# A change to a kernel

A Trainium2 kernel in raw Bass. Each change is traced through the code before it is run; then its result is given, and at the end why.

## The inputs

From the reference program:

~~~python
kernel_name = 'mk_seq_postln_d1_jaxref_r8_39c5bf'
~~~

The reference program's inputs, by name, type and shape:

~~~text
L0_attn_x: float32 [16, 256, 128]
L0_attn_Wg: float32 [128, 128]
L0_attn_bg: float32 [128]
L0_attn_Wv: float32 [128, 128]
L0_attn_bv: float32 [128]
L0_attn_Wo: float32 [128, 128]
L0_attn_bo: float32 [128]
L0_ffn_w_gate: float32 [352, 128]
L0_ffn_w_up: float32 [352, 128]
L0_ffn_w_down: float32 [128, 352]
~~~

## The kernel

This version passes the check below. Parts that the changes do not touch are left out, as marked.

~~~python
from contextlib import ExitStack
import concourse.bass as bass
from concourse import mybir
F32 = mybir.dt.float32
BF16 = mybir.dt.bfloat16
F16 = mybir.dt.float16
I32 = mybir.dt.int32
ALU = mybir.AluOpType
ACT = mybir.ActivationFunctionType
AX = mybir.AxisListType
P = 128
B, T, D = 16, 256, 128
NT = T // P
H = 16
HD = D // H
I = 352
QB = 16
XB = D // QB
HB = I // QB
KC = [(0, 128), (128, 128), (256, 96)]
PAIRS = H // 2
OW = HD + 1
VP = 32
HP = 3 * P
GROUPS = H // 4
GVR, YR, PR = 5, 4, 3
SCW = 384
ROUND = 1.5 * 2.0 ** 22
MASKED = -60000.0
ZS = 256.0
NUDGE = 1.0 + 2.0 ** -22
UNNUDGE = 1.0 - 2.0 ** -22
LN_EPS = 1e-5
N2_LOW, N2_HIGH = 0.25, 1e30
FIRST, LAST = -3, B + 4
BATCH_STEPS = ("x^T psum", "x^T", "gv psum", "g", "v", "g*g", "|g|^2", "|g|")
HEAD_STEPS = ("gene", "norm", "value", "gene^T psum", "gene^T", "norm^T", "dot psum", "norms + 1e-8",
# ... lines 38 to 41 left out
TAIL_STEPS = ("attention^T psum", "attention^T", "projection psum", "x + projection", "y",
# ... lines 43 to 49 left out
BATCH_N, HEAD_N = len(BATCH_STEPS), len(HEAD_STEPS)
ALL_N = BATCH_N + H * HEAD_N + len(TAIL_STEPS)
def before(step, b, hd=None):
    if hd is not None:
        return b * ALL_N + 1 + hd * HEAD_N + (BATCH_N + HEAD_STEPS.index(step))
    if step in BATCH_STEPS:
        return b * ALL_N + 1 + BATCH_STEPS.index(step)
    return b * ALL_N + 1 + (BATCH_N + H * HEAD_N + TAIL_STEPS.index(step))
def need(eng, sem, n):
    if isinstance(n, int) and n <= 0:
        return
    eng.wait_ge(sem, n)
def layer(nc, x, x_turned, wgvT, WoT, bg, bv, bo, w_gate, w_up, w_down, out):
    with ExitStack() as ctx:
        def sb(name, shape, dt=F32):
            return ctx.enter_context(nc.sbuf_tensor(name, shape, dt))
        def ps(name, shape, dt=F32):
            return ctx.enter_context(nc.psum_tensor(name, shape, dt))
        def sem(name):
            return ctx.enter_context(nc.semaphore(name))
        identf = sb("identf", [P, P])
        ident16 = sb("ident16", [P, P], F16)
        onesf = sb("onesf", [P, P])
        ones16 = sb("ones16", [P, P], BF16)
        mask16 = sb("mask16", [P, SCW], F16)
        win16 = sb("win16", [P, SCW], F16)
        pick = sb("pick", [P, 2, 4, OW])
        mhalf = sb("mhalf", [P, 4])
        wgv = sb("wgv", [P, 2 * D])
        woT = sb("woT", [P, D])
        bgrow = sb("bgrow", [1, D])
        bias = sb("bias", [P, 2 * D])
# ... lines 82 to 88 left out
        WQ = 6 * P + I
# ... lines 90 to 117 left out
        AT = sb("AT", [P, 2, 4, T], F16)
        BT = sb("BT", [P, 2, 4, T], F16)
# ... lines 120 to 134 left out
        xr = sb("xr", [P, NT * XB])
        xn = sb("xn", [P, NT * D])
        xu = sb("xu", [P, NT * D])
# ... lines 138 to 143 left out
        hr = sb("hr", [P, NT * HB])
        hrn = sb("hrn", [P, NT, HB])
        hn = sb("hn", [P, NT, I])
        hu = sb("hu", [P, NT, I])
        hm = sb("hm", [P, NT, I])
# ... lines 149 to 158 left out
        S = ps("S", [P, 3, 512])
        OT = ps("OT", [P, 512])
        WA = ps("WA", [P, 512])
        WB = ps("WB", [P, 512])
        WC = ps("WC", [P, 512])
        WD = ps("WD", [P, 512])
# ... lines 165 to 189 left out
        s_B = sem("s_B")
        s_AT = sem("s_AT")
        s_BT = sem("s_BT")
        s_sc = sem("s_sc")
        s_exp = sem("s_exp")
        s_pv = sem("s_pv")
        s_ot = sem("s_ot")
# ... lines 197 to 206 left out
        s_xq = sem("s_xq")
# ... lines 208 to 211 left out
        s_h = sem("s_h")
        s_hs = sem("s_hs")
        s_hrn = sem("s_hrn")
        s_hn = sem("s_hn")
        s_hr = sem("s_hr")
        s_hq = sem("s_hq")
        s_hqT = sem("s_hqT")
# ... lines 219 to 270 left out
        def flag_set(eng):
            eng.wait_ge(s_flag, 1)
            return eng.value_load(flag[0:1, 0:1], min_val=0, max_val=1) == 1
        xv = x.rearrange("b (n p) d -> b p n d", p=P)
        ov = out.rearrange("b (n p) d -> b p n d", p=P)
        def settle(eng):
            eng.nop(nofuse=True)
        def live(x):
            return 0 <= x < B
        def b3(ap, q=QB):
            return ap.rearrange("p (b q) -> p b q", q=q)
        def bc(ap, n):
            return ap.rearrange("p (b a) -> p b a", a=1).to_broadcast([P, ap.shape[-1], n])
        def after_last(eng, *uses):
            for x, s_read, n in uses:
                if live(x):
                    eng.wait_ge(s_read, n)
                    return
        def gate_up_at(x, k):
            if k == 1 and x >= B - 3:
                return S[:, 0, 0:I], S[:, 1, 0:I]
            return WC[:, 0:I], WD[:, 0:I]
        def h_done(x):
            return NT * x + (2 if x < B - 3 else 1)
        def copied(t):
            return t if t <= B else t + 1
        def twice(t):
            return t[:, :, :].rearrange("p q (r d) -> p q r d", r=1).to_broadcast([P, NT * H, 2, HD])
# ... lines 299 to 301 left out
        def _(sp):
            sp.dma_start(xT[:, 0, :], x_turned[0]).then_inc(ld_x[0], 16)
            sp.dma_start(wgv[:, :], wgvT).then_inc(ld_w, 16)
            sp.dma_start(bgrow[:, :], bg.rearrange("(a n) -> a n", a=1)).then_inc(ld_w, 16)
            sp.dma_start(borow[:, :], bo.rearrange("(a n) -> a n", a=1)).then_inc(ld_b, 16)
            sp.dma_start(bvcol[:, :], bv.rearrange("(n a) -> n a", a=1)).then_inc(ld_b, 16)
            sp.dma_start(woT[:, :], WoT).then_inc(ld_b, 16)
            sp.dma_start(xT[:, 1, :], x_turned[1]).then_inc(ld_x[1], 16)
            sp.wait_ge(c_pool, 3)
            for n, w in enumerate((w_gate, w_up)):
                v = wf[:, n * 3 * P:(n + 1) * 3 * P].rearrange("p (c k) -> p c k", k=P)
                sp.dma_start(v[:, 0:2, :], w[0:2 * P].rearrange("(c p) k -> p c k", p=P)).then_inc(ld_f, 16)
                sp.dma_start(v[0:I - 2 * P, 2, :], w[2 * P:I]).then_inc(ld_f, 16)
            sp.dma_start(wf[:, 6 * P:WQ], w_down).then_inc(ld_f, 16)
            for t in range(FIRST, LAST + 2):
                if live(t + 3) and t + 3 >= 2:
                    need(sp, s_gv, t + 2)
                    sp.dma_start(xT[:, (t + 3) % 2, :], x_turned[t + 3]).then_inc(ld_x[(t + 3) % 2], 16)
                if live(t):
                    need(sp, s_ln1, 5 * (t - 2) + 1)
                    sp.dma_start(x_res[:, t % 2], xv[t]).then_inc(ld_r[t % 2], 16)
                if live(t - 5):
                    sp.wait_ge(s_yo, NT * (t - 5) + NT)
                    sp.dma_start(ov[t - 5], yo[:, (t - 5) % 2]).then_inc(st_o[(t - 5) % 2], 16)
            for k in range(2):
                sp.wait_ge(st_o[k], 16 * B // 2)
            with sp.If(flag_set(sp)):
                with sp.Fori(0, B) as b:
                    sp.wait_ge(r_step, before("x^T psum", b))
                    settle(sp)
                    sp.dma_start(r_x[:, :, :], xv[b]).then_inc(r_load, 16)
                    sp.wait_ge(r_step, before("out 1", b) + 1)
                    settle(sp)
                    sp.dma_start(ov[b], r_y1[:, :, :]).then_inc(r_store, 16)
                    sp.wait_ge(r_store, 16 * (b + 1))
                    settle(sp)
        @block.gpsimd
        def _(pool):
            pool.memset(onesf[:, :], 1.0).then_inc(c_pool, 1)
            for n in range(2):
                pool.memset(wf[:, (3 * n + 2) * P:(3 * n + 3) * P], 0.0).then_inc(c_pool, 1)
            pool.memset(identf[:, :], 0.0).then_inc(c_pool, 1)
            pool.memset(win16[:, :], 1.0).then_inc(c_pool, 1)
# ... lines 345 to 348 left out
            def band(m, fill):
                for k, sign in ((0, 1), (1, -1), (2, 1)):
                    blk = m[:, k * P:(k + 1) * P]
                    pool.affine_select(out=blk, in_=blk, compare_op=ALU.is_ge, fill=fill, base=0,
                                       pattern=[[sign, P]], channel_multiplier=-sign).then_inc(c_pool, 1)
            band(win16, 0.0)
            pool.wait_ge(c_pool, 6)
            pool.tensor_copy(ident16[:, :], identf[:, :]).then_inc(c_pool, 1)
            pool.memset(ones16[:, :], 1.0).then_inc(c_pool, 1)
            pool.memset(bias16[:, :], 0.0).then_inc(c_pool, 1)
            pool.memset(mhalf[:, :], -0.5).then_inc(c_pool, 1)
            pool.memset(mask16[:, :], 0.0).then_inc(c_pool, 1)
            pool.wait_ge(c_pool, 14)
            band(mask16, MASKED)
# ... lines 363 to 368 left out
            def values_rest():
                pool.memset(gv[:, 2:GVR, :, H - 1:2 * H, OW:VP], 0.0).then_inc(c_pool, 1)
# ... lines 371 to 385 left out
            def newton(x, steps):
# ... lines 387 to 389 left out
                for k in steps:
# ... lines 391 to 399 left out
                    settle(pool)
                    pool.tensor_scalar(nt0[:, :], nt0[:, :], -0.5, 1.5, ALU.mult, ALU.add).then_inc(s_rn, 1)
                    pool.wait_ge(s_rn, 12 * x + 4 * k + 3)
                    pool.tensor_tensor(y0, nt0[:, :], src, ALU.mult).then_inc(s_rn, 1)
            def h_over_scale(x, k):
                if k == 0:
                    pool.wait_ge(s_hs, 3 * x + 3)
                    need(pool, s_hn, NT * x)
                    pool.tensor_scalar(hrn[:, :, :].rearrange("p n b -> p (n b)"), hr[:, :], UNNUDGE, 1.0,
                                       ALU.mult, ALU.mult).then_inc(s_hrn, 1)
                pool.wait_ge(s_hrn, x + 1)
                need(pool, s_hr, 4 * (NT * (x - 1) + k) + 4)
                pool.tensor_tensor(b3(hn[:, k]), b3(h[:, k]), bc(hrn[:, k], QB), ALU.mult).then_inc(s_hn, 1)
            def h_times_scale(x, k):
                pool.wait_ge(s_hr, 4 * (NT * x + k) + 4)
                need(pool, s_hqT, NT * (x - 1) + k + 1)
                pool.tensor_tensor(b3(hq[:, k, 0:I]), b3(hm[:, k]), bc(hs[:, k], QB), ALU.mult).then_inc(s_hq, 1)
            def rstd(x, mv, ve, r, nm, nb, s_in, n_in, s_out):
                pool.wait_ge(s_in, n_in)
                settle(pool)
                pool.tensor_scalar(ve[:, :], mv[:, :, 1], 1.0, LN_EPS, ALU.mult, ALU.add).then_inc(s_out, 1)
                pool.tensor_scalar(nm[:, :], mv[:, :, 0], -1.0, 1.0, ALU.mult, ALU.mult).then_inc(s_out, 1)
                pool.wait_ge(s_out, 4 * x + 1)
                pool.tensor_tensor(r[:, :], ve[:, :], mhalf[:, 0:NT], ALU.pow).then_inc(s_out, 1)
                pool.wait_ge(s_out, 4 * x + 3)
                pool.tensor_tensor(nb[:, :], nm[:, :], r[:, :], ALU.mult).then_inc(s_out, 1)
# ... lines 426 to 470 left out
        def _(act):
            def exps(x, p):
                if not live(x):
                    return
                group = GROUPS * x + p // 2
                need(act, s_pv, group - PR + 1)
                for k in range(2):
                    hd = 2 * p + k
                    act.wait_ge(s_sc, H * x + hd + 1)
                    act.activation(Pm[:, group % PR, hd % 4, :], S[:, (H * x + hd) % 3, 0:SCW],
                                   ACT.Exp, scale=1.0 / ZS).then_inc(s_exp, 1)
            def ln_apply(yy, r, nb, dst, s_done):
                for k in range(NT):
                    act.activation(dst[:, k, :], yy[:, k, :], ACT.Identity, bias=nb[:, k:k + 1],
                                   scale=r[:, k:k + 1]).then_inc(s_done, 1)
            def values_out(x, half):
                act.wait_ge(s_pv, GROUPS * x + 2 * half + 2)
                need(act, s_ob, x)
                act.activation(OTs[:, half, :], OT[:, 0:T], ACT.Copy).then_inc(s_ot, 1)
            def apply_1(t):
                act.wait_ge(s_rs1, 4 * (t - 2) + 4)
                need(act, s_ln2, 5 * (t - 2 - YR) + 1)
                need(act, s_xq, 9 * (t - 2 - YR) + 5)
                ln_apply(y, rstd1, nb1, y1[:, (t - 2) % YR], s_y1)
            def tanh(x, k):
                act.wait_ge(s_gu, NT * x + k + 1)
                need(act, s_hh, NT * x + k - 1)
                act.activation(th[:, k, :], gate_up_at(x, k)[0], ACT.Tanh, scale=0.5).then_inc(s_th, 1)
            for t in range(FIRST, LAST + 1):
                if t > 0:
                    exps(t, 0)
                if t == B + 1:
                    apply_1(t)
                if live(t - 3):
                    tanh(t - 3, 1)
                if t > 0:
                    exps(t, 1)
                if live(t - 1):
                    values_out(t - 1, 1)
                if live(t + 1):
                    act.wait_ge(s_A, t + 2)
                    need(act, s_sc, H * t)
                    act.activation(AT[:, (t + 1) % 2].rearrange("p c t -> p (c t)"), WB16, ACT.Copy).then_inc(s_AT, 1)
                exps(t, 2)
                if live(t - 2) and t != B + 1:
                    apply_1(t)
                exps(t, 3)
                if live(t - 4):
                    for k, bank in enumerate((WC, WD if t <= B else S[:, 2])):
                        act.wait_ge(s_hqT, NT * (t - 4) + k + 1)
                        need(act, s_dn, t - 4)
                        act.activation(hqT[:, k, :], bank[:, 0:HP], ACT.Copy).then_inc(s_hqTc, 1)
                exps(t, 4)
                if live(t + 1):
                    act.wait_ge(s_B, t + 2)
                    act.activation(BT[:, (t + 1) % 2].rearrange("p c t -> p (c t)"), WB16, ACT.Copy).then_inc(s_BT, 1)
                exps(t, 5)
                if t == B:
                    act.wait_ge(s_aT, t)
                    need(act, s_wo, t - 1)
# ... lines 531 to 544 left out
                    values_out(t, 0)
                exps(t, 6)
                if t == -1:
                    exps(0, 0)
                if live(t + 3):
                    x = t + 3
                    act.wait_ge(s_gv, x + 1)
# ... lines 552 to 581 left out
        def _(pe):
            def biases():
                pe.wait_ge(ld_b, 16 * 3)
                pe.wait_ge(c_dve, 1)
                pe.matmul(WC[:, 0:D], onesf[0:1, :], bgrow[:, :], start=True, stop=True)
                pe.matmul(WC[:, D:2 * D], bvrep[:, :], woT[:, :], start=True, stop=False)
                pe.matmul(WC[:, D:2 * D], onesf[0:1, :], borow[:, :], start=False, stop=True).then_inc(c_pe, 1)
            def turn_gate_up_weights():
                pe.wait_ge(c_dve, 11)
                for n, bank in ((0, WC), (1, WD)):
                    for c, (k0, kn) in enumerate(KC):
                        src = wf[0:kn, (3 * n + c) * P:(3 * n + c + 1) * P]
                        i = pe.transpose(bank[:, k0:k0 + kn], src, identf[0:kn, 0:kn])
                i.then_inc(c_pe, 1)
            def turn_down_weights():
                pe.wait_ge(c_dve, 13)
                for c, (k0, kn) in enumerate(KC):
                    i = pe.transpose(WD[0:kn, c * P:(c + 1) * P], wf[:, 6 * P + k0:6 * P + k0 + kn], identf[:, :])
                i.then_inc(c_pe, 1)
            pe.wait_ge(c_pool, 1)
            pe.wait_ge(ld_w, 16 * 2)
            def scores(x, p):
# ... lines 604 to 607 left out
                    pe.wait_ge(s_BT, x + 1)
                need(pe, s_exp, H * x + 2 * p - 1)
                pair = [(2 * p + k, (H * x + 2 * p + k) % 3) for k in range(2)]
                for hd, bank in pair:
                    pe.matmul(S[:, bank, 0:SCW], ident16[:, :], mask16[:, :], start=True, stop=False)
                for kt, (q0, q1) in enumerate(((0, T), (T, SCW))):
                    for hd, bank in pair:
                        r, c = 32 * (hd % 4), hd // 4
                        i = pe.matmul(S[:, bank, q0:q1], AT[r:r + 32, x % 2, c, kt * P:(kt + 1) * P],
                                      BT[r:r + 32, x % 2, c, T - (q1 - q0):T], start=False, stop=(kt == 1))
                        if kt == 1:
                            i.then_inc(s_sc, 1)
            def values(x, c):
                if not live(x):
                    return
                if c == 0:
                    pe.wait_ge(s_gvc, x + 1)
                    if x == 0:
                        pe.wait_ge(c_pool, 23)
                pe.wait_ge(s_exp, H * x + 4 * c + 4)
                if c % 2 == 0:
                    need(pe, s_ot, 2 * x + c // 2)
                for kt, (q0, q1) in enumerate(((0, T), (T, SCW))):
                    for g in range(4):
                        at = VP * (2 * H * (NT * (x % GVR) + kt) + H + 4 * c + g) - OW * (c % 2)
                        i = pe.matmul(OT[VP * g:VP * (g + 1), T - (q1 - q0):T], gv_flat[:, at:at + VP],
                                      Pm[:, (GROUPS * x + c) % PR, g, q0:q1],
                                      start=(kt == 0 and c % 2 == 0), stop=(kt == 1 and c % 2 == 1))
                i.then_inc(s_pv, 1)
            def values_back(x):
                after_last(pe, (x + 2, s_fit, 8 * (x + 2) + 5))
                after_last(pe, (x + 3, s_gvc, x + 4))
                need(pe, s_attn, x)
                pe.wait_ge(s_ot, 2 * x + 2)
                for n in range(NT):
                    for half in range(2):
                        o = (n * H + 8 * half) * OW
                        i = pe.matmul(WA[:, o:o + 8 * OW], OTs[:, half, n * P:(n + 1) * P],
                                      pick[:, :, :, :].rearrange("p c g e -> p (c g e)"), start=True, stop=True)
                i.then_inc(s_ob, 1)
            def project(t):
                after_last(pe, (t + 2, s_fit, 8 * (t + 2) + 1), (t + 1, s_BT, t + 2),
                           (t - 2, s_ln1, 5 * (t - 2) + 1))
                pe.wait_ge(s_xac, t)
                for k in range(NT):
                    pe.matmul(WB[:, k * D:(k + 1) * D], xaT[:, k * P:(k + 1) * P], woT[:, :],
                              start=(k == 0), stop=False)
                pe.matmul(WB[:, 0:T].rearrange("p (n d) -> p n d", n=NT), ones16[:, :],
                          bias16[:, D:2 * D].rearrange("p (a d) -> p a d", a=1).to_broadcast([P, NT, D]),
                          start=False, stop=True).then_inc(s_wo, 1)
            def gate_up(x, k, g, u):
                lhs = xaT[:, T + k * P:T + (k + 1) * P]
                pe.matmul(g, lhs, wguT[:, 0:I], start=True, stop=True)
                pe.matmul(u, lhs, wguT[:, I:2 * I], start=True, stop=True).then_inc(s_gu, 1)
            def turn16(src, s_done):
                for c in range(4):
                    for n in range(NT):
                        i = pe.transpose(WB16[:, c * T + n * P:c * T + (n + 1) * P], src[:, n * H + 4 * c:n * H + 4 * c + 4].rearrange("p h r d -> p (h r d)"),
                                         ident16[:, :])
                i.then_inc(s_done, 1)
            for t in range(FIRST, LAST + 1):
# ... lines 669 to 708 left out
                if live(t - 4):
                    for k in range(NT):
                        pe.wait_ge(s_hqTc, NT * (t - 4) + (k + 1 if t > B else NT))
                        for n, (k0, kn) in enumerate(KC):
                            i = pe.matmul(WD[:, k * D:(k + 1) * D], hqT[0:kn, k, n * P:(n + 1) * P], wdT[0:kn, n, :],
# ... lines 714 to 729 left out
                    project(t)
                if live(t - 2):
                    after_last(pe, *wc_last)
                    pe.wait_ge(s_xq, 9 * (t - 2) + 9)
                    for k in range(NT):
                        i = pe.transpose(WC[:, T + k * P:T + (k + 1) * P], xm[:, k * D:(k + 1) * D], identf[:, :])
                    i.then_inc(s_xqT, 1)
                if live(t + 3):
# ... lines 738 to 743 left out
                    if t < 0:
                        pe.matmul(genes, onesf[0:1, :], bgrow[:, :].rearrange("p (a d) -> p a d", a=1)
                                  .to_broadcast([1, NT, D]), start=False, stop=True).then_inc(s_gv, 1)
                    else:
                        if t == 0:
                            pe.wait_ge(c_pool, 30)
                        pe.matmul(genes, ones16[:, :],
                                  bias16[:, 0:D].rearrange("p (a d) -> p a d", a=1).to_broadcast([P, NT, D]),
                                  start=False, stop=True).then_inc(s_gv, 1)
                    if t == -3:
                        biases()
# ... lines 755 to 785 left out
            def turn_back(dst, src, rows=P):
                for n in range(NT):
                    i = pe.transpose(dst[0:rows, n * P:(n + 1) * P], src(n), identf[:, :])
                return i
            with pe.If(flag_set(pe)):
                with pe.Fori(0, B) as b:
# ... lines 792 to 842 left out
                    for k in range(NT):
# ... lines 844 to 846 left out
                        pe.matmul(WB[:, 0:I], r_xT[:, k * P:(k + 1) * P], wguT[:, I:2 * I],
                                  start=True, stop=True).then_inc(r_step, 1)
                    pe.wait_ge(r_step, before("hq^T psum", b))
                    settle(pe)
# ... lines 851 to 861 left out
                    i.then_inc(r_step, 1)
        @block.vector
        def _(dve):
            dve.wait_ge(ld_b, 16 * 3)
            dve.wait_ge(c_pool, 1)
            dve.tensor_scalar(bvrep[:, :], onesf[:, :], bvcol[:, 0:1], None, ALU.mult).then_inc(c_dve, 1)
            def weights_to_scale():
                dve.wait_ge(ld_f, 16 * 5)
                dve.tensor_reduce(wq_max[:, :], b3(wf[:, :]), AX.X, ALU.max, apply_absolute_value=True)\
                    .then_inc(c_dve, 1)
                dve.wait_ge(c_dve, 3)
                dve.tensor_scalar(wq_s[:, :], wq_max[:, :], 1.0 / 6.0, 1e-12, ALU.mult, ALU.max).then_inc(c_dve, 1)
                dve.wait_ge(c_dve, 4)
                dve.tensor_scalar(wq_max[:, :], wq_s[:, :], NUDGE, None, ALU.mult).then_inc(c_dve, 1)
                dve.wait_ge(c_dve, 5)
                dve.reciprocal(wq_r[:, :], wq_max[:, :]).then_inc(c_dve, 1)
                dve.wait_ge(c_dve, 6)
                dve.tensor_tensor(b3(wf[:, :]), b3(wf[:, :]), bc(wq_r[:, :], QB), ALU.mult).then_inc(c_dve, 1)
            def weights_exponent():
                dve.wait_ge(c_dve, 7)
                dve.tensor_scalar(wq_u[:, :].bitcast(I32), wf[:, :].bitcast(I32), 0x7F800000, None,
                                  ALU.bitwise_and).then_inc(c_dve, 1)
                dve.wait_ge(c_dve, 8)
                dve.tensor_scalar(wq_u[:, :], wq_u[:, :], 1.0, ROUND, ALU.max, ALU.mult).then_inc(c_dve, 1)
            def weights_round():
                dve.wait_ge(c_dve, 9)
                dve.tensor_tensor(wq_m[:, :], wf[:, :], wq_u[:, :], ALU.add).then_inc(c_dve, 1)
            def weights_grid():
                dve.wait_ge(c_dve, 10)
                dve.tensor_tensor(wq_m[:, :], wq_m[:, :], wq_u[:, :], ALU.subtract).then_inc(s_setup, 1)
            def weights_scaled():
                dve.wait_ge(s_setup, 1)
                dve.tensor_tensor(b3(wf[:, :]), b3(wq_m[:, :]), bc(wq_s[:, :], QB), ALU.mult).then_inc(c_dve, 1)
            def gate_up_weights():
                dve.wait_ge(c_pe, 2)
                dve.tensor_copy(wguT[:, 0:I], WC[:, 0:I]).then_inc(c_dve, 1)
                dve.tensor_copy(wguT[:, I:2 * I], WD[:, 0:I]).then_inc(c_dve, 1)
            def down_weights():
                dve.wait_ge(c_pe, 3)
                dve.tensor_scalar(wdT[:, 0:2, :].rearrange("p c n -> p (c n)"), WD[:, 0:2 * P], 0.5, None,
                                  ALU.mult).then_inc(c_dve, 1)
                dve.tensor_scalar(wdT[0:I - 2 * P, 2, :], WD[0:I - 2 * P, 2 * P:3 * P], 0.5, None,
                                  ALU.mult).then_inc(c_dve, 1)
            def gene_size(x, step):
                need(dve, s_n2, 3 * x + step)
                if step == 0:
                    dve.wait_ge(s_gsq, x + 1)
                    dve.tensor_reduce(n2[:, x, :], gsq[:, :, :], AX.X, ALU.add).then_inc(s_n2, 1)
                elif step == 1:
                    need(dve, s_rn, 12 * x)
                    dve.tensor_scalar(seed[:, :], n2[:, x, :].bitcast(I32), 1, None,
                                      ALU.logical_shift_right).then_inc(s_n2, 1)
                else:
                    dve.tensor_scalar(seed[:, :], seed[:, :], -1.0, float(0x5F3759DF), ALU.mult,
                                      ALU.add).then_inc(s_n2, 1)
            def sizes_in_range():
                every = n2[:, :, :].rearrange("p b h -> p (b h)")
                dve.wait_ge(s_n2, 3 * B)
                dve.tensor_scalar(ok[:, :], every, N2_LOW, None, ALU.is_ge).then_inc(s_okmin, 1)
                dve.wait_ge(s_okmin, 1)
                dve.scalar_tensor_tensor(out=ok[:, :], in0=every, scalar=N2_HIGH, in1=ok[:, :],
                                         op0=ALU.is_le, op1=ALU.mult).then_inc(s_okmin, 1)
                dve.wait_ge(s_okmin, 2)
                dve.tensor_reduce(ok[:, 0:1], ok[:, :], AX.X, ALU.min).then_inc(s_okmin, 1)
            def ln_sums(x, s, yy, st):
                dve.wait_ge(s, 5 * x + 1)
                for k in range(NT):
                    dve.bn_stats(st[:, k, :], yy[:, k, :]).then_inc(s, 1)
            def ln_aggr(x, s, st, mv):
                dve.wait_ge(s, 5 * x + 3)
                settle(dve)
                for k in range(NT):
                    dve.bn_aggr(mv[:, k, :], st[:, k, :]).then_inc(s, 1)
            def residual_1(x):
                dve.wait_ge(s_wo, x + 1)
                dve.wait_ge(ld_r[x % 2], 16 * (x // 2 + 1))
                need(dve, s_y1, NT * x)
                dve.tensor_tensor(y[:, :, :], x_res[:, x % 2],
                                  WB[:, 0:T].rearrange("p (n d) -> p n d", n=NT), ALU.add).then_inc(s_ln1, 1)
            def residual_2(t):
                dve.wait_ge(s_dn, t - 3)
                need(dve, s_yo, NT * (t - 4))
                dve.tensor_tensor(y2[:, :, :], y1[:, (t - 4) % YR],
                                  WD[:, 0:T].rearrange("p (n d) -> p n d", n=NT), ALU.add).then_inc(s_ln2, 1)
            def gate(x, k):
                dve.wait_ge(s_th, NT * x + k + 1)
                need(dve, s_h, NT * x + k)
                dve.scalar_tensor_tensor(out=hh[:, :], in0=th[:, k, :], scalar=1.0, in1=gate_up_at(x, k)[0],
                                         op0=ALU.add, op1=ALU.mult).then_inc(s_hh, 1)
            def up(x, k):
                dve.wait_ge(s_hh, NT * x + k + 1)
                need(dve, s_hn, NT * (x - 1) + k + 1)
                dve.tensor_tensor(h[:, k, :], hh[:, :], gate_up_at(x, k)[1], ALU.mult).then_inc(s_h, 1)
            def round_h(x, k, step):
                n = 4 * (NT * x + k) + step
                if step == 0:
                    dve.wait_ge(s_hn, NT * x + k + 1)
                    dve.tensor_scalar(hu[:, k].bitcast(I32), hn[:, k].bitcast(I32), 0x7F800000, None,
                                      ALU.bitwise_and).then_inc(s_hr, 1)
                    return
                dve.wait_ge(s_hr, n)
                if step == 1:
                    dve.tensor_scalar(hu[:, k], hu[:, k], 1.0, ROUND, ALU.max, ALU.mult).then_inc(s_hr, 1)
                elif step == 2:
                    need(dve, s_hq, NT * (x - 1) + k + 1)
                    dve.tensor_tensor(hm[:, k], hn[:, k], hu[:, k], ALU.add).then_inc(s_hr, 1)
                else:
                    dve.tensor_tensor(hm[:, k], hm[:, k], hu[:, k], ALU.subtract).then_inc(s_hr, 1)
            def h_scale(x, step):
                need(dve, s_hs, 3 * x + step)
                if step == 0:
                    dve.wait_ge(s_h, NT * x + NT)
                    dve.tensor_reduce(hmax[:, :], b3(h[:, :, :].rearrange("p n i -> p (n i)")), AX.X, ALU.max,
                                      apply_absolute_value=True).then_inc(s_hs, 1)
                elif step == 1:
                    need(dve, s_hq, NT * x)
                    dve.tensor_scalar(hs[:, :, :].rearrange("p n b -> p (n b)"), hmax[:, :], 1.0 / 6.0, 2e-12,
                                      ALU.mult, ALU.max).then_inc(s_hs, 1)
                else:
                    need(dve, s_hrn, x)
                    dve.reciprocal(hr[:, :], hs[:, :, :].rearrange("p n b -> p (n b)")).then_inc(s_hs, 1)
            def quant_x(x, step):
                y1f = y1[:, x % YR].rearrange("p n d -> p (n d)")
                if step:
                    dve.wait_ge(s_xq, 9 * x + step)
                if step == 0:
                    dve.wait_ge(s_y1, NT * x + NT)
                    i = dve.tensor_reduce(xmax[:, :], b3(y1f), AX.X, ALU.max, apply_absolute_value=True)
                elif step == 1:
                    i = dve.tensor_scalar(xs[:, :], xmax[:, :], 1.0 / 6.0, 1e-12, ALU.mult, ALU.max)
                elif step == 2:
                    i = dve.reciprocal(xr[:, :], xs[:, :])
                elif step == 3:
                    i = dve.scalar_tensor_tensor(out=b3(xn[:, :]), in0=b3(y1f), scalar=UNNUDGE, in1=bc(xr[:, :], QB),
                                                 op0=ALU.mult, op1=ALU.mult)
                elif step == 4:
                    i = dve.tensor_scalar(xu[:, :].bitcast(I32), xn[:, :].bitcast(I32), 0x7F800000, None,
                                          ALU.bitwise_and)
                elif step == 5:
                    i = dve.tensor_scalar(xu[:, :], xu[:, :], 1.0, ROUND, ALU.max, ALU.mult)
                elif step == 6:
                    i = dve.tensor_tensor(xn[:, :], xn[:, :], xu[:, :], ALU.add)
                elif step == 7:
                    i = dve.tensor_tensor(xn[:, :], xn[:, :], xu[:, :], ALU.subtract)
                else:
                    need(dve, s_xqT, x)
                    i = dve.tensor_tensor(b3(xm[:, :]), b3(xn[:, :]), bc(xs[:, :], QB), ALU.mult)
                i.then_inc(s_xq, 1)
            for t in range(FIRST, LAST + 1):
                if live(t - 2) and t != B + 1:
# ... lines 1012 to 1035 left out
                if t == 2:
                    gate_up_weights()
                if t == B + 1:
                    for step in range(9):
                        quant_x(t - 2, step)
                    residual_2(t)
                    ln_sums(t - 4, s_ln2, y2, st2)
# ... lines 1043 to 1048 left out
                if live(t + 1):
                    dve.wait_ge(s_Bhi, t + 2)
                    need(dve, s_B, t + 1)
                    dve.tensor_tensor(B16[:, :, 1:4:2, :], twice(Bf), B16[:, :, 0:3:2, :], ALU.subtract).then_inc(s_Blo, 1)
                if live(t - 3):
                    h_scale(t - 3, 1)
                if live(t + 2):
# ... lines 1056 to 1058 left out
                    dve.tensor_tensor(gh[:, :, :],
                                      gv[:, (t + 2) % GVR, :, 0:H, 0:HD].rearrange("p n h d -> p n h d"),
                                      bc(rn[:, :], HD), ALU.mult).then_inc(s_gh, 1)
                if t == -2:
                    for k in range(3):
# ... lines 1064 to 1066 left out
                if t == B:
# ... lines 1068 to 1071 left out
                    need(dve, s_aT, t - 1)
                    dve.tensor_tensor(attn[:, :, :], o[:, :, 0:HD], bc(orec[:, :], HD), ALU.mult).then_inc(s_attn, 1)
                if live(t - 2) and t != B + 1:
                    quant_x(t - 2, 0)
# ... lines 1076 to 1083 left out
                if live(t - 1) and t < B:
                    dve.wait_ge(s_on, t)
                    need(dve, s_aT, t - 1)
                    dve.tensor_tensor(attn[:, :, :], o[:, :, 0:HD], bc(orec[:, :], HD), ALU.mult).then_inc(s_attn, 1)
                if live(t - 2) and t != B + 1:
                    quant_x(t - 2, 4)
                    quant_x(t - 2, 5)
                if live(t + 2):
                    dve.wait_ge(s_Ahi, t + 3)
                    need(dve, s_A, t + 2)
                    dve.tensor_tensor(A16[:, :, 2:4, :], twice(gh), A16[:, :, 0:2, :], ALU.subtract).then_inc(s_Alo, 1)
                if live(t - 2) and t != B + 1:
                    quant_x(t - 2, 6)
                    quant_x(t - 2, 7)
                    quant_x(t - 2, 8)
                if t == 2:
                    down_weights()
                if live(t - 3):
                    round_h(t - 3, 0, 0)
                    round_h(t - 3, 0, 1)
                    round_h(t - 3, 0, 2)
                if live(t - 4) and t != B + 1:
                    residual_2(t)
                if live(t - 3):
                    round_h(t - 3, 0, 3)
                if live(t - 4) and t != B + 1:
                    ln_sums(t - 4, s_ln2, y2, st2)
                if t == B:
                    residual_1(B - 1)
                    ln_sums(B - 1, s_ln1, y, st1)
                if live(t - 3):
                    round_h(t - 3, 1, 0)
                if t == B:
                    ln_aggr(B - 1, s_ln1, st1, mv1)
                if live(t - 4) and t != B + 1:
# ... lines 1119 to 1121 left out
                    dve.wait_ge(s_win, t + 3)
                    dve.tensor_tensor(gw[:, :, :].rearrange("p h d -> p (h d)"), gh[:, :, :].rearrange("p h d -> p (h d)"),
                                      WB[:, 0:T], ALU.mult).then_inc(s_fit, 1)
                if live(t - 3):
                    round_h(t - 3, 1, 1)
                if live(t + 2):
                    dve.wait_ge(s_fit, n + 1)
                    dve.tensor_reduce(rs[:, :], gw[:, :, :], AX.X, ALU.add).then_inc(s_fit, 1)
                if live(t - 3):
                    round_h(t - 3, 1, 2)
                if live(t + 2):
                    dve.wait_ge(s_fit, n + 2)
                    dve.tensor_scalar(den[:, :], rs[:, :], 0.5 / T, 1.0, ALU.mult, ALU.add).then_inc(s_fit, 1)
                if live(t - 3):
                    round_h(t - 3, 1, 3)
                if live(t + 2):
                    dve.wait_ge(s_fit, n + 3)
                    dve.reciprocal(rden[:, :], den[:, :]).then_inc(s_fit, 1)
# ... lines 1140 to 1148 left out
                if t == -3:
                    dve.wait_ge(c_pe, 1)
                    dve.tensor_copy(bias[:, :], WC[:, 0:2 * D]).then_inc(c_dve, 1)
                if t == 0:
                    weights_to_scale()
# ... lines 1154 to 1356 left out
def kernel(**inputs):
# ... lines 1358 to 1371 left out
    for name, a in laid.items():
        a = np.ascontiguousarray(a)
        arrays[name + "_dram"] = a
        args.append(nc.dram_tensor(name + "_dram", a.shape, mybir.dt.from_np(a.dtype), kind="ExternalInput").ap())
    out = nc.dram_tensor("out_dram", (B, T, D), F32, kind="ExternalOutput").ap()
# ... lines 1377 to 1379 left out
~~~

## The check

Each version is built for the chip and then run in the instruction-level simulator with its race detector on. The run must end, and the outputs must be finite and agree with the reference within bounds. A version can fail by a data race, a semaphore race, a deadlock, NaN or inf, wrong values, a read of memory that it has not written, or a refusal by the build. The simulator fills memory that was never written with NaN and refuses most reads of bytes that still belong to an earlier tile.

## Change 1, to the kernel above

~~~diff
--- before.py
+++ after.py
@@ -27,9 +27,11 @@
 SCW = 384
 ROUND = 1.5 * 2.0 ** 22
 MASKED = -60000.0
+KG = 32
 ZS = 256.0
 NUDGE = 1.0 + 2.0 ** -22
 UNNUDGE = 1.0 - 2.0 ** -22
+STEP, STEP_OFF = 2.0 ** 22, -4.0
 LN_EPS = 1e-5
 N2_LOW, N2_HIGH = 0.25, 1e30
 FIRST, LAST = -3, B + 4
@@ -75,6 +77,7 @@
         win16 = sb("win16", [P, SCW], F16)
         pick = sb("pick", [P, 2, 4, OW])
         mhalf = sb("mhalf", [P, 4])
+        off = sb("off", [P, 1])
         wgv = sb("wgv", [P, 2 * D])
         woT = sb("woT", [P, D])
         bgrow = sb("bgrow", [1, D])
@@ -190,6 +193,7 @@
         s_B = sem("s_B")
         s_AT = sem("s_AT")
         s_BT = sem("s_BT")
+        s_far = sem("s_far")
         s_sc = sem("s_sc")
         s_exp = sem("s_exp")
         s_pv = sem("s_pv")
@@ -212,6 +216,9 @@
         s_h = sem("s_h")
         s_hs = sem("s_hs")
         s_hrn = sem("s_hrn")
+        s_xu = sem("s_xu")
+        s_hu = sem("s_hu")
+        s_off = sem("s_off")
         s_hn = sem("s_hn")
         s_hr = sem("s_hr")
         s_hq = sem("s_hq")
@@ -338,6 +345,7 @@
         @block.gpsimd
         def _(pool):
             pool.memset(onesf[:, :], 1.0).then_inc(c_pool, 1)
+            pool.memset(off[:, :], STEP_OFF).then_inc(s_off, 1)
             for n in range(2):
                 pool.memset(wf[:, (3 * n + 2) * P:(3 * n + 3) * P], 0.0).then_inc(c_pool, 1)
             pool.memset(identf[:, :], 0.0).then_inc(c_pool, 1)
@@ -405,13 +413,13 @@
                 if k == 0:
                     pool.wait_ge(s_hs, 3 * x + 3)
                     need(pool, s_hn, NT * x)
-                    pool.tensor_scalar(hrn[:, :, :].rearrange("p n b -> p (n b)"), hr[:, :], UNNUDGE, 1.0,
+                    pool.tensor_scalar(hrn[:, :, :].rearrange("p n b -> p (n b)"), hr[:, :], -UNNUDGE, 1.0,
                                        ALU.mult, ALU.mult).then_inc(s_hrn, 1)
                 pool.wait_ge(s_hrn, x + 1)
-                need(pool, s_hr, 4 * (NT * (x - 1) + k) + 4)
+                need(pool, s_hr, 2 * (NT * (x - 1) + k) + 2)
                 pool.tensor_tensor(b3(hn[:, k]), b3(h[:, k]), bc(hrn[:, k], QB), ALU.mult).then_inc(s_hn, 1)
             def h_times_scale(x, k):
-                pool.wait_ge(s_hr, 4 * (NT * x + k) + 4)
+                pool.wait_ge(s_hr, 2 * (NT * x + k) + 2)
                 need(pool, s_hqT, NT * (x - 1) + k + 1)
                 pool.tensor_tensor(b3(hq[:, k, 0:I]), b3(hm[:, k]), bc(hs[:, k], QB), ALU.mult).then_inc(s_hq, 1)
             def rstd(x, mv, ve, r, nm, nb, s_in, n_in, s_out):
@@ -487,10 +495,18 @@
                 act.wait_ge(s_pv, GROUPS * x + 2 * half + 2)
                 need(act, s_ob, x)
                 act.activation(OTs[:, half, :], OT[:, 0:T], ACT.Copy).then_inc(s_ot, 1)
+            def step_of_x(x):
+                if x == 0:
+                    act.wait_ge(s_off, 1)
+                act.wait_ge(s_xq, 7 * x + 4)
+                act.activation(xu[:, :], xn[:, :], ACT.Abs, bias=off[:, :], scale=STEP).then_inc(s_xu, 1)
+            def step_of_h(x, k):
+                act.wait_ge(s_hn, NT * x + k + 1)
+                act.activation(hu[:, k], hn[:, k], ACT.Abs, bias=off[:, :], scale=STEP).then_inc(s_hu, 1)
             def apply_1(t):
                 act.wait_ge(s_rs1, 4 * (t - 2) + 4)
                 need(act, s_ln2, 5 * (t - 2 - YR) + 1)
-                need(act, s_xq, 9 * (t - 2 - YR) + 5)
+                need(act, s_xq, 7 * (t - 2 - YR) + 4)
                 ln_apply(y, rstd1, nb1, y1[:, (t - 2) % YR], s_y1)
             def tanh(x, k):
                 act.wait_ge(s_gu, NT * x + k + 1)
@@ -520,10 +536,16 @@
                         act.wait_ge(s_hqT, NT * (t - 4) + k + 1)
                         need(act, s_dn, t - 4)
                         act.activation(hqT[:, k, :], bank[:, 0:HP], ACT.Copy).then_inc(s_hqTc, 1)
+                if live(t - 3):
+                    step_of_h(t - 3, 0)
+                if live(t - 2):
+                    step_of_x(t - 2)
                 exps(t, 4)
                 if live(t + 1):
                     act.wait_ge(s_B, t + 2)
                     act.activation(BT[:, (t + 1) % 2].rearrange("p c t -> p (c t)"), WB16, ACT.Copy).then_inc(s_BT, 1)
+                if live(t - 3):
+                    step_of_h(t - 3, 1)
                 exps(t, 5)
                 if t == B:
                     act.wait_ge(s_aT, t)
@@ -545,6 +567,7 @@
                     values_out(t, 0)
                 exps(t, 6)
                 if t == -1:
+                    act.wait_ge(s_far, 3 * (P // KG - 1))
                     exps(0, 0)
                 if live(t + 3):
                     x = t + 3
@@ -608,15 +631,22 @@
                     pe.wait_ge(s_BT, x + 1)
                 need(pe, s_exp, H * x + 2 * p - 1)
                 pair = [(2 * p + k, (H * x + 2 * p + k) % 3) for k in range(2)]
-                for hd, bank in pair:
-                    pe.matmul(S[:, bank, 0:SCW], ident16[:, :], mask16[:, :], start=True, stop=False)
-                for kt, (q0, q1) in enumerate(((0, T), (T, SCW))):
+                for kt in range(NT):
                     for hd, bank in pair:
                         r, c = 32 * (hd % 4), hd // 4
-                        i = pe.matmul(S[:, bank, q0:q1], AT[r:r + 32, x % 2, c, kt * P:(kt + 1) * P],
-                                      BT[r:r + 32, x % 2, c, T - (q1 - q0):T], start=False, stop=(kt == 1))
-                        if kt == 1:
-                            i.then_inc(s_sc, 1)
+                        for k0 in range(0, P, KG):
+                            at, n = (k0, P + KG) if kt == 0 else (T + k0, P - k0)
+                            q = kt * P + k0
+                            pe.matmul(S[k0:k0 + KG, bank, at:at + n], AT[r:r + 32, x % 2, c, q:q + KG],
+                                      BT[r:r + 32, x % 2, c, q:q + n], start=(kt == 0), stop=False)
+                near = mask16[:, :].rearrange("p (b c) -> p b c", c=P)
+                for n, (hd, bank) in enumerate(pair):
+                    m = 32 * (hd % 4)
+                    for k0 in range(0, P, KG):
+                        i = pe.matmul(S[k0:k0 + KG, bank, 0:SCW].rearrange("p (b c) -> p b c", c=P)[:, :, k0:k0 + KG],
+                                      ident16[m:m + KG, m:m + KG], near[m:m + KG, :, m:m + KG],
+                                      start=False, stop=True)
+                    i.then_inc(s_sc, 1)
             def values(x, c):
                 if not live(x):
                     return
@@ -730,7 +760,7 @@
                     project(t)
                 if live(t - 2):
                     after_last(pe, *wc_last)
-                    pe.wait_ge(s_xq, 9 * (t - 2) + 9)
+                    pe.wait_ge(s_xq, 7 * (t - 2) + 7)
                     for k in range(NT):
                         i = pe.transpose(WC[:, T + k * P:T + (k + 1) * P], xm[:, k * D:(k + 1) * D], identf[:, :])
                     i.then_inc(s_xqT, 1)
@@ -862,6 +892,10 @@
                     i.then_inc(r_step, 1)
         @block.vector
         def _(dve):
+            for k0 in range(0, P, KG):
+                for a, b in ((0, k0), (k0 + P + KG, T), (T, T + k0)):
+                    if a < b:
+                        dve.memset(S[k0:k0 + KG, :, a:b], MASKED).then_inc(s_far, 1)
             dve.wait_ge(ld_b, 16 * 3)
             dve.wait_ge(c_pool, 1)
             dve.tensor_scalar(bvrep[:, :], onesf[:, :], bvcol[:, 0:1], None, ALU.mult).then_inc(c_dve, 1)
@@ -953,20 +987,15 @@
                 need(dve, s_hn, NT * (x - 1) + k + 1)
                 dve.tensor_tensor(h[:, k, :], hh[:, :], gate_up_at(x, k)[1], ALU.mult).then_inc(s_h, 1)
             def round_h(x, k, step):
-                n = 4 * (NT * x + k) + step
                 if step == 0:
-                    dve.wait_ge(s_hn, NT * x + k + 1)
-                    dve.tensor_scalar(hu[:, k].bitcast(I32), hn[:, k].bitcast(I32), 0x7F800000, None,
-                                      ALU.bitwise_and).then_inc(s_hr, 1)
-                    return
-                dve.wait_ge(s_hr, n)
-                if step == 1:
-                    dve.tensor_scalar(hu[:, k], hu[:, k], 1.0, ROUND, ALU.max, ALU.mult).then_inc(s_hr, 1)
-                elif step == 2:
+                    dve.wait_ge(s_hu, NT * x + k + 1)
                     need(dve, s_hq, NT * (x - 1) + k + 1)
-                    dve.tensor_tensor(hm[:, k], hn[:, k], hu[:, k], ALU.add).then_inc(s_hr, 1)
+                    op = ALU.add
                 else:
-                    dve.tensor_tensor(hm[:, k], hm[:, k], hu[:, k], ALU.subtract).then_inc(s_hr, 1)
+                    dve.wait_ge(s_hr, 2 * (NT * x + k) + 1)
+                    op = ALU.subtract
+                dve.scalar_tensor_tensor(out=hm[:, k], in0=hu[:, k], scalar=ROUND, in1=hm[:, k] if step else hn[:, k],
+                                         op0=ALU.max, op1=op).then_inc(s_hr, 1)
             def h_scale(x, step):
                 need(dve, s_hs, 3 * x + step)
                 if step == 0:
@@ -983,7 +1012,7 @@
             def quant_x(x, step):
                 y1f = y1[:, x % YR].rearrange("p n d -> p (n d)")
                 if step:
-                    dve.wait_ge(s_xq, 9 * x + step)
+                    dve.wait_ge(s_xq, 7 * x + step)
                 if step == 0:
                     dve.wait_ge(s_y1, NT * x + NT)
                     i = dve.tensor_reduce(xmax[:, :], b3(y1f), AX.X, ALU.max, apply_absolute_value=True)
@@ -992,17 +1021,15 @@
                 elif step == 2:
                     i = dve.reciprocal(xr[:, :], xs[:, :])
                 elif step == 3:
-                    i = dve.scalar_tensor_tensor(out=b3(xn[:, :]), in0=b3(y1f), scalar=UNNUDGE, in1=bc(xr[:, :], QB),
+                    i = dve.scalar_tensor_tensor(out=b3(xn[:, :]), in0=b3(y1f), scalar=-UNNUDGE, in1=bc(xr[:, :], QB),
                                                  op0=ALU.mult, op1=ALU.mult)
                 elif step == 4:
-                    i = dve.tensor_scalar(xu[:, :].bitcast(I32), xn[:, :].bitcast(I32), 0x7F800000, None,
-                                          ALU.bitwise_and)
+                    dve.wait_ge(s_xu, x + 1)
+                    i = dve.scalar_tensor_tensor(out=xn[:, :], in0=xu[:, :], scalar=ROUND, in1=xn[:, :],
+                                                 op0=ALU.max, op1=ALU.add)
                 elif step == 5:
-                    i = dve.tensor_scalar(xu[:, :], xu[:, :], 1.0, ROUND, ALU.max, ALU.mult)
-                elif step == 6:
-                    i = dve.tensor_tensor(xn[:, :], xn[:, :], xu[:, :], ALU.add)
-                elif step == 7:
-                    i = dve.tensor_tensor(xn[:, :], xn[:, :], xu[:, :], ALU.subtract)
+                    i = dve.scalar_tensor_tensor(out=xn[:, :], in0=xu[:, :], scalar=ROUND, in1=xn[:, :],
+                                                 op0=ALU.max, op1=ALU.subtract)
                 else:
                     need(dve, s_xqT, x)
                     i = dve.tensor_tensor(b3(xm[:, :]), b3(xn[:, :]), bc(xs[:, :], QB), ALU.mult)
@@ -1036,7 +1063,7 @@
                 if t == 2:
                     gate_up_weights()
                 if t == B + 1:
-                    for step in range(9):
+                    for step in range(7):
                         quant_x(t - 2, step)
                     residual_2(t)
                     ln_sums(t - 4, s_ln2, y2, st2)
@@ -1085,34 +1112,27 @@
                     dve.wait_ge(s_on, t)
                     need(dve, s_aT, t - 1)
                     dve.tensor_tensor(attn[:, :, :], o[:, :, 0:HD], bc(orec[:, :], HD), ALU.mult).then_inc(s_attn, 1)
-                if live(t - 2) and t != B + 1:
-                    quant_x(t - 2, 4)
-                    quant_x(t - 2, 5)
                 if live(t + 2):
                     dve.wait_ge(s_Ahi, t + 3)
                     need(dve, s_A, t + 2)
                     dve.tensor_tensor(A16[:, :, 2:4, :], twice(gh), A16[:, :, 0:2, :], ALU.subtract).then_inc(s_Alo, 1)
                 if live(t - 2) and t != B + 1:
+                    quant_x(t - 2, 4)
+                    quant_x(t - 2, 5)
                     quant_x(t - 2, 6)
-                    quant_x(t - 2, 7)
-                    quant_x(t - 2, 8)
                 if t == 2:
                     down_weights()
                 if live(t - 3):
                     round_h(t - 3, 0, 0)
-                    round_h(t - 3, 0, 1)
-                    round_h(t - 3, 0, 2)
                 if live(t - 4) and t != B + 1:
                     residual_2(t)
                 if live(t - 3):
-                    round_h(t - 3, 0, 3)
+                    round_h(t - 3, 0, 1)
                 if live(t - 4) and t != B + 1:
                     ln_sums(t - 4, s_ln2, y2, st2)
                 if t == B:
                     residual_1(B - 1)
                     ln_sums(B - 1, s_ln1, y, st1)
-                if live(t - 3):
-                    round_h(t - 3, 1, 0)
                 if t == B:
                     ln_aggr(B - 1, s_ln1, st1, mv1)
                 if live(t - 4) and t != B + 1:
@@ -1122,18 +1142,16 @@
                     dve.wait_ge(s_win, t + 3)
                     dve.tensor_tensor(gw[:, :, :].rearrange("p h d -> p (h d)"), gh[:, :, :].rearrange("p h d -> p (h d)"),
                                       WB[:, 0:T], ALU.mult).then_inc(s_fit, 1)
-                if live(t - 3):
-                    round_h(t - 3, 1, 1)
                 if live(t + 2):
                     dve.wait_ge(s_fit, n + 1)
                     dve.tensor_reduce(rs[:, :], gw[:, :, :], AX.X, ALU.add).then_inc(s_fit, 1)
                 if live(t - 3):
-                    round_h(t - 3, 1, 2)
+                    round_h(t - 3, 1, 0)
                 if live(t + 2):
                     dve.wait_ge(s_fit, n + 2)
                     dve.tensor_scalar(den[:, :], rs[:, :], 0.5 / T, 1.0, ALU.mult, ALU.add).then_inc(s_fit, 1)
                 if live(t - 3):
-                    round_h(t - 3, 1, 3)
+                    round_h(t - 3, 1, 1)
                 if live(t + 2):
                     dve.wait_ge(s_fit, n + 3)
                     dve.reciprocal(rden[:, :], den[:, :]).then_inc(s_fit, 1)
~~~

### Trace

1. The diff, hunk by hunk.
 - Constants: `KG = 32`, `STEP, STEP_OFF = 2.0 ** 22, -4.0`.
 - New SBUF `off` [P,1]; new semaphores `s_far`, `s_xu`, `s_hu`, `s_off`; Pool memset of `off`.
 - Pool: `hrn` negated; `s_hr` counts go from 4 to 2 per half.
 - ACT: new `step_of_x` and `step_of_h` write `xu` and `hu`; `apply_1` counts in sevens; both are placed in the loop between the `hqT` copies and `exps(t, 5)`; `s_far` wait before `exps(0, 0)`.
 - PE: `scores` becomes 32-partition pieces of `S`, with the mask last; the `xm` transposes wait for `7 * (t - 2) + 7`.
 - DVE: memsets of the untouched columns of `S`; `round_h` has two steps, `quant_x` seven; the calls are regrouped, including `range(7)` at `t == B + 1`.

2. Do the pieces of `S` cover 0:384 with what ACT reads? For k0=0, kt=0 writes 0:160 and kt=1 writes 256:384; the memset supplies 160:256. For k0=96, kt=0 writes 96:256 and kt=1 352:384; memsets supply 0:96 and 256:352. For k0=32 and 64 three memsets each. The increments total 1+3+3+2 = 9, and `3 * (P // KG - 1)` is 9. BT columns end at 96+160=256. Covered.

3. Do the accumulate bits hold? kt=0 has `start=True` in each bank × quadrant, kt=1 has `start=False` on disjoint columns, which the Trainium skill's PSUM page says overwrites where the bit is clear. The mask piece adds at columns k0, 128+k0, 256+k0 (32 each), all just written. Any 32×32 diagonal block of a band is the same triangle, so `near[m:m + KG, :, m:m + KG]` is right for each k0. The mask uses row tile `m = 32 * (hd % 4)`, the same as the head's `r`, so no two row tiles meet in one bank within a head; the next user of the bank sits behind `need(pe, s_exp, ...)`. Key block k0 needs queries k0 to k0+159, which is n=160. `i.then_inc(s_sc, 1)` fires once per head on the last piece; matmuls complete in program order by the TensorE page.

4. Do the `S` memsets race with anything? They are first on the DVE queue, in fp32, 32 partitions. ACT waits `s_far` 9 before its first read at t=-1. The late `gate_up_at` writes to `S` start with x=13, behind all of `exps`, which follow that wait. Closed for these accesses.

5. Is the rounding still right? Take xn=-v. ACT gives |2^22·xn − 4|; DVE takes M = max(that, 1.5·2^22), adds xn, then computes M − (M + xn) = −round(xn) = round(v). For |v| in [2,4), M lies near 2^23..2^24 with ulp 1; in [4,6], ulp 2; below 2, ulp 0.5. Near xn=+2 the −4 keeps M+xn from crossing with half-integer M: xn=2−2^-23 gives M=2^23−4.5 and a sum of about 2^23−2.5, exact on the 0.5 grid. For xn=−2, M=2^23+4 and the sum is 2^23+2. Ties at 1.75, 2.5, 5 have M an even multiple of the ulp. The values hold.

6. Buffer reuse. `xu` for x+1 is written after `s_xq` 7(x+1)+4, past step 5 of x. `hu[:, k]` for x is written after `s_hn` NT·x+k+1, and the Pool wrote that `hn` only after `s_hr` 2(NT(x−1)+k)+2, so both old reads are over. `y1` is last read by step 3 of `quant_x`, count 7x+4. `off` is covered by `s_off` at x=0, and `step_of_h` first runs at t=3. No race here.

7. New cross-engine waits: can DVE, ACT and Pool form a cycle in a middle trip, t=8? DVE issues `h_scale(5, 1)` before the `quant_x(6, 0)` group, then `quant_x(6, 4)` waits `s_xu` ≥ 7. ACT does `hqT` copies for 4, `step_of_h(5, 0)` (waits `s_hn` ≥ 11), then `step_of_x(6)`. The Pool makes `hn` for 5 after `s_hs` ≥ 18. In the printed lines `h_scale(5, 1)` precedes the quantisation; step 2 of `h_scale` is in an unprinted part, as is the Pool's own order. Nothing printed contradicts a middle trip.

8. The last trips: t = B+1 = 17. The DVE body starts with the block
 `if t == B + 1: for step in range(7): quant_x(t - 2, step)`, so x=15. It stands before the line `if live(t - 3): h_scale(t - 3, 1)`, x=14.
 - `quant_x(15, 4)` does `dve.wait_ge(s_xu, x + 1)`, value 16.
 - `s_xu` is incremented only by `step_of_x`; the 16th is `step_of_x(15)`, in ACT's t=17 trip.
 - ACT at t=17 first runs `if live(t - 3): step_of_h(t - 3, 0)`, and `live(14)` is true. It does `act.wait_ge(s_hn, NT * x + k + 1)`, value 2·14+0+1 = 29.

9. Who makes `s_hn` 29? `h_over_scale(14, 0)` on the Pool: `pool.wait_ge(s_hs, 3 * x + 3)`, value 45. `s_hs` is raised by `h_scale` on DVE, three per batch; 45 needs all three steps of `h_scale(14)`. Step 1 is printed after the t=17 quantisation block, and DVE is stuck at step 4 of that block. So `s_hs` stays at 43 at most.

10. Could `h_scale(14, 1)` have run in an earlier trip? The call is `h_scale(t - 3, 1)`, so x=14 belongs to t=17 alone. Its step 0 also needs `s_h` 30, hence `tanh(14, 1)`, which ACT issues in t=17 too. Could ACT skip `step_of_h`? Its guard has no `t != B + 1` and ACT issues in order. The cycle is DVE `quant_x(15, 4)` → ACT `step_of_x(15)` → behind `step_of_h(14, 0)` → Pool `h_over_scale(14, 0)` → DVE `h_scale(14, 1)` → behind `quant_x(15, 4)`. Before the change the block at B+1 waited for no ACT result after `apply_1`, which was moved to the front of ACT's trip for this purpose.

11. Weighing: operands are legal, the mask and rounding hold, and no earlier race was found in the printed lines. The cycle in steps 8 to 10 occurs on every schedule, since each edge is a queue order or a semaphore wait. The forecast is a run that stops near the tail at t=17 with DVE, ACT and Pool waiting on each other.

Verdict before the run: it deadlocks (chance of passing: 4 in 100).

### Result

The version deadlocked.

~~~text
DeadlockException: Deadlock detected!
simulate(): machine quiescent with 14 timeline(s) still parked — deadlock:
  Core 0: PL waits for DVE, DVE waits for ACT, ACT waits for PL.
  The program has branches, so an instruction said to be still to come may never run.
  Core 0: PL is stuck at I-1244 (EventSemaphore, just before kernel.py:416): s_hs (Sem151) is 42 and must be >= 45. DVE I-9792 (TensorReduce, kernel.py:1003) would add 1, but comes 16 instructions after I-9768, where DVE is stuck; 5 more instructions would add to it.
  Core 0: DVE is stuck at I-9768 (TensorScalarPtr, kernel.py:1028): s_xu (Sem153) is 15 and must be >= 16. ACT I-2698 (Activation, kernel.py:502) would add 1, but comes 1 instruction after I-2696, where ACT i
~~~

## Trying a fix

Steps 8 to 10 found this cycle: PL at `s_hs` 42 of 45 is `h_over_scale(14, 0)`, and DVE at `s_xu` 15 of 16 is `quant_x(15, 4)`. The message is cut at ACT's own wait; `step_of_h(14, 0)` just before `step_of_x(15)` fits it. ACT must issue `step_of_x` first.

~~~diff
--- before.py
+++ after.py
@@ -537,8 +537,8 @@
                         need(act, s_dn, t - 4)
                         act.activation(hqT[:, k, :], bank[:, 0:HP], ACT.Copy).then_inc(s_hqTc, 1)
-                if live(t - 3):
-                    step_of_h(t - 3, 0)
                 if live(t - 2):
                     step_of_x(t - 2)
+                if live(t - 3):
+                    step_of_h(t - 3, 0)
                 exps(t, 4)
                 if live(t + 1):
~~~

`step_of_x(15)` needs `s_xq` 109, which DVE raises before it parks, and the failed run shows ACT reaching this place. `s_xu` then reaches 16 and DVE can go on to `h_scale(14, 0)`. In other trips the new ACT order matches DVE's, where `quant_x(t - 2, 4)` precedes `round_h(t - 3, 0, 0)`. No count or buffer changes. What remains is a second fault hidden in the tail or in values never compared so far. Chance of passing: 85 in 100.

The patched version passed the check.

The run confirms that the swap ends the deadlock and that the outputs agree; the patched version was not run on a chip. It cures the fault by order alone, keeping the whole change. In every trip where both run, `step_of_h(t - 3, 0)` now also waits behind `step_of_x(t - 2)`. "ACT must issue `step_of_x` first" is too strong: confining the swap to `t == B + 1` should suffice (not run), since the failed run got through every earlier trip in the old order. The DVE's call of `h_scale(14, 0)` and the Pool's order of calls are in left-out lines, so that nothing else holds them back is shown by the pass and not by the printed code.

## Why change 1 failed

The rule comes from the code and the message: in-order queues whose waits form a ring never move. In the earlier passing kernel `quant_x` formed `xu` on DVE, so none of its nine steps waited on a semaphore that ACT raises after `apply_1`. The Trainium skill's debugging page lists an unsatisfiable set of semaphore waits as a cause of hangs, so a chip would hang too (not run).

The trace in hindsight. The forecast was right, and steps 8 to 10 decided it. Step 9's "43 at most" is a bound that holds, though not the tightest one: step 0 of `h_scale(14)` is also behind the stuck instruction, as the pending TensorReduce shows.

Step 6 is false in "`y1` is last read by step 3 of `quant_x`": `residual_2` reads `y1[:, (t - 4) % YR]` two trips later, and `apply_1` covers that with its `s_ln2` wait.

Step 10 is false in "waited for no ACT result after `apply_1`": the block also holds `residual_2(t)`, whose `s_dn` wait needs PE's down projection of batch 13, and that waits for `s_hqTc` from ACT's `hqT` copies of the same trip. In the failing version those copies come ahead of `step_of_h(14, 0)` in ACT's queue, so the ring stands without them.

Step 4's "behind all of `exps`" rests on left-out PE lines, and step 7 on left-out DVE and Pool lines. The pass of the patched version answers the rounding, mask and coverage doubts for the simulator.

To carry over. When part of a chain moves from one engine to another, recheck every trip, and above all a special-cased one where one queue issues that chain in a different order: the new wait must be met by an instruction that no later work of the waiting engine holds back.
